# Layer-normalised attention, then a top-1 expert feed-forward on sorted tokens

A Trainium2 kernel in raw Bass, and a series of changes to it. Each change is traced through the code, then its result is given.

The kernel works in explicit blocks for five engines, with semaphores as the only order between them and with `Fori` loops whose wait targets depend on the loop counter. Per batch it normalises `X`, forms queries and keys, splits each into three bf16 parts and writes these to `q_rows` and `k_rows`; 64 units (batch and head) are then loaded through four slots of `QA` and `KA`. For each unit the tensor engine makes scores in `SC` for the row maximum and transposed scores in `ST` for the exponential; the vector engine reduces the maximum, the pool engine splits it into `mparts`, and it returns as three extra contraction rows of `QA`. The pipeline runs two units ahead: `scores` of unit `u + 2` is issued while unit `u` is weighed. After the output projection, tokens are gated, sorted into 39 tiles of 128 rows by expert, run through a two-slot weight ring, and gathered back for the residual sum.

## The inputs

The reference program's inputs, by name, type and shape:

~~~text
L0_attn_x: float32 [4, 1024, 128]
L0_attn_Wq: float32 [128, 128]
L0_attn_bq: float32 [128]
L0_attn_Wk: float32 [128, 128]
L0_attn_bk: float32 [128]
L0_attn_Wv: float32 [128, 128]
L0_attn_bv: float32 [128]
L0_attn_Wo: float32 [128, 128]
L0_attn_bo: float32 [128]
L0_ffn_centroids: float32 [8, 128]
L0_ffn_ln_g: float32 [8, 128]
L0_ffn_ln_b: float32 [8, 128]
L0_ffn_w1: float32 [8, 128, 512]
L0_ffn_b1: float32 [8, 512]
L0_ffn_w2: float32 [8, 512, 128]
L0_ffn_b2: float32 [8, 128]
~~~

## The kernel

This version passes the check below.

~~~python
import concourse.bass as bass
import concourse.mybir as mybir
from contextlib import ExitStack
F32 = mybir.dt.float32
BF16 = mybir.dt.bfloat16
I32 = mybir.dt.int32
ALU = mybir.AluOpType
ACT = mybir.ActivationFunctionType
AX = mybir.AxisListType
P = 128
B, S, D = 4, 1024, 128
H = 16
DK = D // H
E, F = 8, 512
EPS = 1e-5
TPB = S // P
T = B * TPB
NU = B * H
NPAIR = NU // 2
PARTS = 3
ROWS = PARTS * PARTS * DK
SROWS = ROWS + PARTS
SLOTS = 4
QUADS = NU // SLOTS
VC = 32
QUART = S // 4
HALF = 512
FC = F // P
SORTED = T + E - 1
SCALE = float(DK) ** -0.5
def ge(eng, sem, value):
    if isinstance(value, int) and value <= 0:
        return
    eng.wait_ge(sem, value)
def bare(eng, held, *waits):
    waits = [(s, v) for s, v in waits if not (isinstance(v, int) and v <= 0)]
    waits = [(s, v if isinstance(v, int) else eng.to_reg(v)) for s, v in waits]
    eng.wait_ge(*held)
    for s, v in waits:
        eng.wait_ge(s, v)
def chain(eng, sem, base=0):
    n = [0]
    def step(ins):
        n[0] += 1
        ins.then_inc(sem, 1)
        eng.wait_ge(sem, base + n[0])
    step.count = n
    return step
def build(nc, x, Wq, bq, Wk, bk, Wv, bv, Wo, bo, cent, ln_g, ln_b, w1, b1, w2, b2, out):
    ctx = ExitStack()
    with ctx:
        def sb(name, shape, dt=F32):
            return ctx.enter_context(nc.sbuf_tensor(name, shape, dt))
        def sem(name):
            return ctx.enter_context(nc.semaphore(name))
        q_rows = nc.dram_tensor("q_rows", (B, P, PARTS * PARTS * S), BF16, kind="Internal").ap()
        k_rows = nc.dram_tensor("k_rows", (B, P, PARTS * PARTS * S), BF16, kind="Internal").ap()
        q_unit = q_rows.rearrange("b (h d) (r s) -> (b h) (d r) s", d=DK, s=S)
        k_unit = k_rows.rearrange("b (h d) (r s) -> (b h) (d r) s", d=DK, s=S)
        sorted_x = nc.dram_tensor("sorted_x", (SORTED * P, D), F32, kind="Internal").ap()
        sorted_y = nc.dram_tensor("sorted_y", (SORTED * P, D), F32, kind="Internal").ap()
        wq_s, wk_s, wv_s, wo_s = (sb(n, [P, D]) for n in ("wq_s", "wk_s", "wv_s", "wo_s"))
        bq_s, bk_s = sb("bq_s", [P, 1]), sb("bk_s", [P, 1])
        bv_s, bo_s = sb("bv_s", [1, D]), sb("bo_s", [1, D])
        cent_s, centT = sb("cent_s", [E, D]), sb("centT", [P, E])
        gb_s, gbT = sb("gb_s", [2 * E, D]), sb("gbT", [P, 2 * E])
        b1_s, b1T = sb("b1_s", [E * FC, P]), sb("b1T", [P, E * FC])
        b2_s = sb("b2_s", [1, E * D])
        w1_s, w2_s = sb("w1_s", [P, E * F]), sb("w2_s", [P, E * F])
        ident, identb = sb("ident", [P, P]), sb("identb", [P, P], BF16)
        ones_row = sb("ones_row", [1, P])
        before = sb("before", [P, P], BF16)
        onesb = sb("onesb", [P, P], BF16)
        zeros = sb("zeros", [P, D])
        X = sb("X", [P, T, D])
        Vall = sb("Vall", [P, NU * TPB * DK])
        A = sb("A", [P, T, D])
        U2 = sb("U2", [P, T, D])
        XN = sb("XN", [P, T, D])
        stats, mv = sb("stats", [P, TPB, 6]), sb("mv", [P, TPB, 2])
        rstd, vpe, root, newt = (sb(n, [P, TPB]) for n in ("rstd", "vpe", "root", "newt"))
        xnT = sb("xnT", [P, S])
        full = sb("full", [P, 2, S])
        rest = sb("rest", [P, 2, S])
        parts = sb("parts", [P, 2, PARTS, S], BF16)
        QA, KA = sb("QA", [P, SLOTS, S], BF16), sb("KA", [P, SLOTS, S], BF16)
        Vst = sb("Vst", [P, SLOTS, TPB, VC])
        probs = sb("probs", [P, 2, S])
        max2 = sb("max2", [P, 2, TPB, 2])
        negmax, mrest = sb("negmax", [P, TPB]), sb("mrest", [P, 2, TPB])
        mparts = sb("mparts", [P, PARTS, TPB], BF16)
        shiftT = sb("shiftT", [PARTS * TPB, SLOTS, P], BF16)
        O_s = sb("O_s", [P, QUART])
        rec = sb("rec", [P, TPB, 2])
        aff, eq = sb("aff", [P, T, E]), sb("eq", [P, T, E])
        top, alpha, pick = sb("top", [P, T]), sb("alpha", [P, T]), sb("pick", [P, T])
        first_w = sb("first_w", [P, E])
        hot, hotb = sb("hot", [P, T, E]), sb("hotb", [P, T, E], BF16)
        tot, cum = sb("tot", [P, E, T]), sb("cum", [P, E, T])
        zrow = sb("zrow", [P, E * T])
        cnt, cnti = sb("cnt", [P, E]), sb("cnti", [P, E], I32)
        padded, ends, start = sb("padded", [P, E]), sb("ends", [P, E]), sb("start", [P, E])
        cstart = sb("cstart", [P, E])
        place, slot_f, slot_i = sb("place", [P, T, E]), sb("slot_f", [P, T]), sb("slot_i", [P, T], I32)
        tile_at, tile_cmp = sb("tile_at", [P, SORTED]), sb("tile_cmp", [P, SORTED, E])
        tile_ef, tile_e = sb("tile_ef", [P, SORTED]), sb("tile_e", [P, SORTED], I32)
        xs = sb("xs", [P, 2, D])
        xsT = sb("xsT", [P, 2, P])
        w1r, w2r = full[:, :, 0:F], full[:, :, F:2 * F]
        gbr, b1r, b2r = sb("gbr", [P, 2, 2]), sb("b1r", [P, 2, FC]), sb("b2r", [1, 2, D])
        hT = rest[:, :, 0:F]
        ys = sb("ys", [P, 2, D])
        yg = U2
        ST = [ctx.enter_context(nc.psum_tensor(f"ST{i}", [P, S], F32)) for i in range(2)]
        SC = [ctx.enter_context(nc.psum_tensor(f"SC{i}", [P, HALF], F32)) for i in range(2)]
        OB = ctx.enter_context(nc.psum_tensor("OB", [P, HALF], F32))
        MB = ctx.enter_context(nc.psum_tensor("MB", [P, HALF], F32))
        MT = MB[0:PARTS * TPB, 2 * P:2 * P + P // 2].bitcast(BF16)
        x_in, w_in, ffn_in = sem("x_in"), sem("w_in"), sem("ffn_in")
        consts, table_in, table_T, table_out = sem("consts"), sem("table_in"), sem("table_T"), sem("table_out")
        pool_step, dve_step, act_step = sem("pool_step"), sem("dve_step"), sem("act_step")
        var_ok, root_ok = sem("var_ok"), sem("root_ok")
        normed, xnT_ps, xnT_sb = sem("normed"), sem("xnT_ps"), sem("xnT_sb")
        qk_ps, v_ps, full_ok, v_ok = sem("qk_ps"), sem("v_ps"), sem("full_ok"), sem("v_ok")
        part1, rest1, part2, part3, rows_out = (sem(n) for n in ("part1", "rest1", "part2", "part3", "rows_out"))
        qk_loaded = [sem(f"qk_loaded{j}") for j in range(SLOTS)]
        shift_loaded = [sem(f"shift_loaded{j}") for j in range(SLOTS)]
        s_written, s_read = sem("s_written"), sem("s_read")
        st_written, p_ready, pv_done = sem("st_written"), sem("p_ready"), sem("pv_done")
        v_ready, max_ready, mparts_ready = sem("v_ready"), sem("max_ready"), sem("mparts_ready")
        mT_written, mT_copied = sem("mT_written"), sem("mT_copied")
        o_copied, o_transposed, o_rec, o_normed = (sem(n) for n in ("o_copied", "o_transposed", "o_rec", "o_normed"))
        a_ps, a_sb, y_ps, x1_ok = sem("a_ps"), sem("a_sb"), sem("y_ps"), sem("x1_ok")
        u_ok, u_ps, u_sb, aff_ps, aff_ok, xn_ok = (sem(n) for n in ("u_ok", "u_ps", "u_sb", "aff_ps", "aff_ok", "xn_ok"))
        res_ok, gate_ok, hot_ok, rank_ps, slots_ok = (sem(n) for n in ("res_ok", "gate_ok", "hot_ok", "rank_ps", "slots_ok"))
        zeroed, scattered = sem("zeroed"), sem("scattered")
        xs_in = [sem(f"xs_in{i}") for i in range(2)]
        ys_out = [sem(f"ys_out{i}") for i in range(2)]
        xs_ps, xs_sb, ring_ok, h_ps, h_act, h_dve, f_ps, f_sb = (
            sem(n) for n in ("xs_ps", "xs_sb", "ring_ok", "h_ps", "h_act", "h_dve", "f_ps", "f_sb"))
        gathered, final_ok, out_done = sem("gathered"), sem("final_ok"), sem("out_done")
        W_LOADS, FFN_LOADS, CONSTS = 8, 7, 11
        TABLES = 3
        block = ctx.enter_context(nc.Block())
        @block.sync
        def _(sp):
            sp.dma_start(X[:], x.rearrange("b (t p) d -> p (b t) d", p=P)).then_inc(x_in, 16)
            for dst, src in ((wq_s, Wq), (wk_s, Wk), (wv_s, Wv), (wo_s, Wo)):
                sp.dma_start(dst[:], src).then_inc(w_in, 16)
            for dst, src in ((bq_s, bq), (bk_s, bk)):
                sp.dma_start(dst[:], src.rearrange("(p a) -> p a", a=1)).then_inc(w_in, 16)
            for dst, src in ((bv_s, bv), (bo_s, bo)):
                sp.dma_start(dst[:], src.rearrange("(a n) -> a n", a=1)).then_inc(w_in, 16)
            sp.dma_start(cent_s[:], cent).then_inc(ffn_in, 16)
            sp.dma_start(gb_s[0:E, :], ln_g).then_inc(ffn_in, 16)
            sp.dma_start(gb_s[E:2 * E, :], ln_b).then_inc(ffn_in, 16)
            sp.dma_start(b1_s[:], b1.rearrange("e (c p) -> (e c) p", p=P)).then_inc(ffn_in, 16)
            sp.dma_start(b2_s[:], b2.rearrange("e d -> (e d)").rearrange("(a n) -> a n", a=1)).then_inc(ffn_in, 16)
            sp.dma_start(w1_s[:].rearrange("p (e f) -> p e f", e=E), w1.rearrange("e p f -> p e f")).then_inc(ffn_in, 16)
            sp.dma_start(w2_s[:].rearrange("p (e c d) -> p e c d", e=E, c=FC),
                         w2.rearrange("e (c p) d -> p e c d", p=P)).then_inc(ffn_in, 16)
            with sp.Fori(0, B) as b:
                sp.wait_ge(part3, 2 * b + 2)
                for i in range(PARTS):
                    sp.dma_start(q_rows[bass.ds(b, 1), :, i * PARTS * S:(i + 1) * PARTS * S]
                                 .rearrange("a p (j s) -> (a p) j s", j=PARTS),
                                 parts[:, 0, i].unsqueeze(1).to_broadcast([P, PARTS, S])).then_inc(rows_out, 16)
                sp.dma_start(k_rows[bass.ds(b, 1)].rearrange("a p (i n) -> (a p) i n", i=PARTS),
                             parts[:, 1].rearrange("p j s -> p (j s)").unsqueeze(1).to_broadcast([P, PARTS, PARTS * S])
                             ).then_inc(rows_out, 16)
            sp.wait_ge(rows_out, 16 * (PARTS + 1) * B)
            sp.wait_ge(consts, CONSTS)
            def load(n, j):
                ge(sp, st_written, TPB * (n - SLOTS + 1))
                sp.dma_start(QA[0:ROWS, j], q_unit[bass.ds(n, 1)].rearrange("a r s -> (a r) s")).then_inc(qk_loaded[j], 16)
                sp.dma_start(KA[0:ROWS, j], k_unit[bass.ds(n, 1)].rearrange("a r s -> (a r) s")).then_inc(qk_loaded[j], 16)
            def shift(n, j):
                sp.wait_ge(mT_copied, n + 1)
                for i in range(PARTS):
                    sp.dma_start(QA[ROWS + i:ROWS + i + 1, j, :].rearrange("a (t q) -> a t q", t=TPB),
                                 shiftT[TPB * i:TPB * (i + 1), j, :]).then_inc(shift_loaded[j], 16)
            for n in range(SLOTS):
                load(n, n)
            shift(0, 0)
            def slot(u, j, last=False):
                if not (last and j > 0) and not (isinstance(u, int) and u == 0):
                    load(u + 3, (j + 3) % SLOTS)
                if not (last and j == SLOTS - 1):
                    shift(u + 1, (j + 1) % SLOTS)
            for j in range(SLOTS):
                slot(j, j)
            with sp.Fori(1, QUADS - 1) as q:
                for j in range(SLOTS):
                    slot(q * SLOTS + j, j)
            for j in range(SLOTS):
                slot(NU - SLOTS + j, j, last=True)
            sp.wait_ge(scattered, 16 * T)
            def load_x(n, i):
                ge(sp, xs_ps, n - 1)
                sp.dma_start(xs[:, i], sorted_x[bass.ds(n * P, P), :]).then_inc(xs_in[i], 16)
            def store_y(n, i):
                sp.wait_ge(f_sb, n + 1)
                sp.dma_start(sorted_y[bass.ds(n * P, P), :], ys[:, i]).then_inc(ys_out[i], 16)
            load_x(0, 0)
            load_x(1, 1)
            store_y(0, 0)
            load_x(2, 0)
            with sp.Fori(0, (SORTED - 3) // 2) as r:
                store_y(r * 2 + 1, 1)
                load_x(r * 2 + 3, 1)
                store_y(r * 2 + 2, 0)
                load_x(r * 2 + 4, 0)
            assert SORTED % 2 == 1
            store_y(SORTED - 2, 1)
            store_y(SORTED - 1, 0)
            for b in range(B):
                sp.wait_ge(final_ok, b + 1)
                sp.dma_start(out[b].rearrange("(t p) d -> p t d", p=P), yg[:, b * TPB:(b + 1) * TPB]).then_inc(out_done, 16)
            sp.wait_ge(out_done, 16 * B)
            for i in range(2):
                sp.wait_ge(ys_out[i], 16 * ((SORTED + 1 - i) // 2))
            sp.wait_ge(zeroed, 16 * SORTED)
        @block.gpsimd
        def _(pool):
            nc.gpsimd.memset(ident[:], 0.0).then_inc(pool_step, 1)
            nc.gpsimd.memset(identb[:], 0.0).then_inc(pool_step, 1)
            nc.gpsimd.memset(before[:], 1.0).then_inc(pool_step, 1)
            nc.gpsimd.memset(Vst[:], 0.0).then_inc(pool_step, 1)
            nc.gpsimd.memset(ones_row[:], 1.0).then_inc(consts, 1)
            nc.gpsimd.memset(onesb[:], 1.0).then_inc(consts, 1)
            nc.gpsimd.memset(zeros[:], 0.0).then_inc(consts, 1)
            nc.gpsimd.memset(zrow[:], 0.0).then_inc(consts, 1)
            nc.gpsimd.iota(first_w[:], [[-1, E]], base=E, channel_multiplier=0,
                           allow_small_or_imprecise_dtypes=True).then_inc(consts, 1)
            nc.gpsimd.iota(tile_at[:], [[P, SORTED]], base=0, channel_multiplier=0,
                           allow_small_or_imprecise_dtypes=True).then_inc(consts, 1)
            pool.wait_ge(pool_step, 4)
            for m in (ident, identb):
                nc.gpsimd.affine_select(out=m[:], in_=m[:], compare_op=ALU.not_equal, fill=1.0, base=0,
                                        pattern=[[-1, P]], channel_multiplier=1).then_inc(consts, 1)
            nc.gpsimd.affine_select(out=before[:], in_=before[:], compare_op=ALU.is_gt, fill=0.0, base=0,
                                    pattern=[[1, P]], channel_multiplier=-1).then_inc(consts, 1)
            for j in range(SLOTS):
                last = nc.gpsimd.memset(Vst[:, j, :, 2 * DK + j % 2:2 * DK + j % 2 + 1], 1.0)
                last.then_inc(consts if j == SLOTS - 1 else pool_step, 1)
            with pool.Fori(0, B) as b:
                for i in range(2):
                    pool.wait_ge(part1, 2 * b + 1 + i)
                    nc.gpsimd.tensor_tensor(rest[:, i], full[:, i], parts[:, i, 0], ALU.subtract).then_inc(rest1, 1)
                for i in range(2):
                    pool.wait_ge(part2, 2 * b + 1 + i)
                    nc.gpsimd.tensor_tensor(parts[:, i, 2], rest[:, i], parts[:, i, 1], ALU.subtract).then_inc(part3, 1)
            for n in range(SORTED):
                pool.dma_start(sorted_x[n * P:(n + 1) * P, :], zeros[:]).then_inc(zeroed, 16)
            pool.wait_ge(v_ok, 2 * B)
            MSTEPS = 3
            def unit(n, j):
                bare(pool, (v_ok, 2 * B), (pv_done, TPB * (n - SLOTS + 1)))
                nc.gpsimd.tensor_copy(Vst[:, j, :, (j % 2) * DK:(j % 2 + 1) * DK],
                                      Vall[:, bass.ds(n * (TPB * DK), TPB * DK)].rearrange("p (t d) -> p t d", d=DK)
                                      ).then_inc(v_ready, 1)
                bare(pool, (v_ok, 2 * B), (max_ready, n + 1), (mT_written, n))
                step = chain(pool, pool_step, POOL0 + n * MSTEPS)
                step(nc.gpsimd.tensor_copy(mparts[:, 0], negmax[:]))
                nc.gpsimd.tensor_tensor(mrest[:, 0], negmax[:], mparts[:, 0], ALU.subtract).then_inc(pool_step, 1)
                step.count[0] += 1
                bare(pool, (v_ok, 2 * B), (pool_step, POOL0 + n * MSTEPS + step.count[0]))
                step(nc.gpsimd.tensor_copy(mparts[:, 1], mrest[:, 0]))
                nc.gpsimd.tensor_tensor(mparts[:, 2], mrest[:, 0], mparts[:, 1], ALU.subtract).then_inc(mparts_ready, 1)
                assert step.count[0] == MSTEPS
            POOL0 = 4 + SLOTS - 1
            for j in range(SLOTS):
                unit(j, j)
            with pool.Fori(1, QUADS) as q:
                for j in range(SLOTS):
                    unit(q * SLOTS + j, j)
            with pool.Fori(0, B) as b:
                pool.wait_ge(u_ok, b + 1)
                nc.gpsimd.tensor_tensor(X[:, bass.ds(b * TPB, TPB)], X[:, bass.ds(b * TPB, TPB)],
                                        U2[:, bass.ds(b * TPB, TPB)], ALU.add).then_inc(res_ok, 1)
            pool.wait_ge(zeroed, 16 * SORTED)
            pool.wait_ge(slots_ok, 2)
            for t in range(T):
                pool.indirect_dma_start(sorted_x, bass.IndirectOffsetOnAxis(slot_i[:, t:t + 1], 0),
                                        XN[:, t], None).then_inc(scattered, 16)
            def expert(n, i):
                bare(pool, (slots_ok, 2), (f_ps, n - 1))
                e = pool.value_load(tile_e[0:1, bass.ds(n, 1)], min_val=0, max_val=E - 1)
                nc.gpsimd.tensor_copy(gbr[:, i], gbT[:].rearrange("p (k e) -> p k e", k=2)[:, :, bass.ds(e, 1)]
                                      .rearrange("p k a -> p (k a)"))
                nc.gpsimd.tensor_copy(w1r[:, i], w1_s[:, bass.ds(e * F, F)])
                nc.gpsimd.tensor_copy(b1r[:, i], b1T[:, bass.ds(e * FC, FC)])
                nc.gpsimd.tensor_copy(b2r[:, i], b2_s[:, bass.ds(e * D, D)])
                nc.gpsimd.tensor_copy(w2r[:, i], w2_s[:, bass.ds(e * F, F)]).then_inc(ring_ok, 1)
            pool.wait_ge(table_out, TABLES)
            pool.wait_ge(ffn_in, 16 * FFN_LOADS)
            expert(0, 0)
            expert(1, 1)
            expert(2, 0)
            with pool.Fori(0, (SORTED - 3) // 2) as r:
                expert(r * 2 + 3, 1)
                expert(r * 2 + 4, 0)
            for i in range(2):
                pool.wait_ge(ys_out[i], 16 * ((SORTED + 1 - i) // 2))
            for t in range(T):
                pool.indirect_dma_start(yg[:, t], None, sorted_y,
                                        bass.IndirectOffsetOnAxis(slot_i[:, t:t + 1], 0)).then_inc(gathered, 16)
        @block.scalar
        def _(act):
            act.wait_ge(w_in, 16 * W_LOADS)
            with act.Fori(0, B) as b:
                act.wait_ge(var_ok, b + 1)
                nc.scalar.activation(root[:], vpe[:], ACT.Sqrt).then_inc(root_ok, 1)
                for c in range(2):
                    act.wait_ge(xnT_ps, 2 * b + c + 1)
                    nc.scalar.activation(xnT[:, c * HALF:(c + 1) * HALF], SC[c][:], ACT.Copy).then_inc(xnT_sb, 1)
                for i, bias in enumerate((bq_s, bk_s)):
                    act.wait_ge(qk_ps, 2 * b + i + 1)
                    act.wait_ge(part3, 2 * b)
                    act.wait_ge(rows_out, b * (16 * (PARTS + 1)))
                    nc.scalar.activation(full[:, i], ST[i][:], ACT.Identity, bias=bias[:]).then_inc(full_ok, 1)
                    act.wait_ge(full_ok, 2 * b + i + 1)
                    nc.scalar.activation(parts[:, i, 0], full[:, i], ACT.Copy).then_inc(part1, 1)
                for c, bank in enumerate((OB, MB)):
                    act.wait_ge(v_ps, 2 * b + c + 1)
                    nc.scalar.activation(
                        Vall[:, bass.ds(b * (H * TPB * DK), H * TPB * DK)]
                        .rearrange("p (h t d) -> p h t d", h=H, t=TPB)[:, :, 4 * c:4 * c + 4, :]
                        .rearrange("p h t d -> p t h d"),
                        bank[:].rearrange("p (t h d) -> p t h d", t=4, h=H), ACT.Copy).then_inc(v_ok, 1)
            def exp_tile(u, i):
                act.wait_ge(st_written, u * TPB + i + 1)
                ge(act, pv_done, u * TPB + i - 1)
                nc.scalar.activation(probs[:, i % 2], ST[i % 2][:], ACT.Exp, scale=SCALE).then_inc(p_ready, 1)
            def take_o(pair):
                act.wait_ge(pv_done, (pair + 1) * (2 * TPB))
                ge(act, o_transposed, pair)
                nc.scalar.activation(O_s[:], OB[:, 0:QUART], ACT.Copy).then_inc(o_copied, 1)
            def slot(q, j):
                u = q * SLOTS + j
                exp_tile(u, 0)
                if j % 2 == 0 and not (isinstance(u, int) and u == 0):
                    take_o(q * 2 + j // 2 - 1)
                for i in range(1, TPB):
                    exp_tile(u, i)
            for j in range(SLOTS):
                slot(0, j)
            with act.Fori(1, QUADS) as q:
                for j in range(SLOTS):
                    slot(q, j)
            take_o(NPAIR - 1)
            with act.Fori(0, B) as b:
                for c in range(2):
                    act.wait_ge(a_ps, 2 * b + c + 1)
                    nc.scalar.activation(xnT[:, c * HALF:(c + 1) * HALF], SC[c][:], ACT.Copy).then_inc(a_sb, 1)
                act.wait_ge(var_ok, B + b * 2 + 1)
                nc.scalar.activation(root[:], vpe[:], ACT.Sqrt).then_inc(root_ok, 1)
                for c in range(2):
                    act.wait_ge(u_ps, 2 * b + c + 1)
                    nc.scalar.activation(xnT[:, c * HALF:(c + 1) * HALF], SC[c][:], ACT.Copy).then_inc(u_sb, 1)
                act.wait_ge(var_ok, B + b * 2 + 2)
                nc.scalar.activation(root[:], vpe[:], ACT.Sqrt).then_inc(root_ok, 1)
                act.wait_ge(aff_ps, b + 1)
                nc.scalar.activation(aff[:, bass.ds(b * TPB, TPB)],
                                     MB[:, 0:TPB * E].rearrange("p (t e) -> p t e", e=E), ACT.Copy).then_inc(aff_ok, 1)
            act.wait_ge(gate_ok, 1)
            nc.scalar.activation(alpha[:], top[:], ACT.Sigmoid).then_inc(act_step, 1)
            def tile(n, i):
                act.wait_ge(xs_ps, n + 1)
                act.wait_ge(ring_ok, n + 1)
                ge(act, h_ps, n - 1)
                nc.scalar.activation(xsT[:, i], SC[i][:, 0:P], ACT.Identity, bias=gbr[:, i, 1:2],
                                     scale=gbr[:, i, 0:1]).then_inc(xs_sb, 1)
                act.wait_ge(h_ps, n + 1)
                ge(act, f_ps, n - 1)
                for c in range(2):
                    nc.scalar.activation(hT[:, i, c * P:(c + 1) * P], ST[i][:, c * P:(c + 1) * P], ACT.Relu,
                                         bias=b1r[:, i, c:c + 1]).then_inc(h_act, 1)
            tile(0, 0)
            tile(1, 1)
            tile(2, 0)
            with act.Fori(0, (SORTED - 3) // 2) as r:
                tile(r * 2 + 3, 1)
                tile(r * 2 + 4, 0)
        @block.vector
        def _(dve):
            LN_STEPS = 8
            def norm(src, dst, base, nth):
                step = chain(dve, dve_step, base)
                for t in range(TPB):
                    last = nc.vector.bn_stats(stats[:, t], src(t))
                last.then_inc(dve_step, 1)
                step.count[0] += 1
                bare(dve, (x_in, 16), (dve_step, base + step.count[0]))
                for t in range(TPB):
                    last = nc.vector.bn_aggr(mv[:, t], stats[:, t])
                step(last)
                nc.vector.tensor_scalar(vpe[:], mv[:, :, 1], EPS, None, ALU.add).then_inc(var_ok, 1)
                dve.wait_ge(root_ok, nth + 1)
                step(nc.vector.reciprocal(rstd[:], root[:]))
                step(nc.vector.tensor_tensor(newt[:], rstd[:], rstd[:], ALU.mult))
                step(nc.vector.tensor_tensor(newt[:], newt[:], vpe[:], ALU.mult))
                step(nc.vector.tensor_scalar(newt[:], newt[:], -0.5, 1.5, ALU.mult, ALU.add))
                step(nc.vector.tensor_tensor(rstd[:], rstd[:], newt[:], ALU.mult))
                for t in range(TPB):
                    last = nc.vector.tensor_scalar(dst(t), src(t), mv[:, t, 0:1], rstd[:, t:t + 1], ALU.subtract, ALU.mult)
                step(last)
                assert step.count[0] == LN_STEPS
            def tile_of(tensor, b, t):
                return tensor[:, bass.ds(b * TPB + t, 1)].rearrange("p a d -> p (a d)")
            nc.vector.memset(KA[64:SROWS], 1.0).then_inc(consts, 1)
            dve.wait_ge(x_in, 16)
            with dve.Fori(0, B) as b:
                bare(dve, (x_in, 16), (xnT_ps, 2 * b))
                norm(lambda t: tile_of(X, b, t), lambda t: XN[:, t], b * LN_STEPS, b)
                nc.vector.tensor_copy(newt[:], rstd[:]).then_inc(normed, 1)
                for i in range(2):
                    dve.wait_ge(rest1, 2 * b + i + 1)
                    nc.vector.tensor_copy(parts[:, i, 1], rest[:, i]).then_inc(part2, 1)
            dve.wait_ge(table_T, TABLES)
            nc.vector.tensor_copy(centT[:], OB[:, 0:E]).then_inc(table_out, 1)
            nc.vector.tensor_copy(gbT[:], OB[:, 64:64 + 2 * E]).then_inc(table_out, 1)
            nc.vector.tensor_copy(b1T[:], OB[:, 128:128 + E * FC]).then_inc(table_out, 1)
            def max_tile(n, i, j):
                for c in range(2):
                    dve.wait_ge(s_written, n * (2 * TPB) + 2 * i + c + 1)
                    nc.vector.tensor_reduce(max2[:, j % 2, i, c:c + 1], SC[c][:], axis=AX.X, op=ALU.max).then_inc(s_read, 1)
            def max_end(n, j):
                dve.wait_ge(s_read, (n + 1) * (2 * TPB))
                ge(dve, mparts_ready, n)
                nc.vector.tensor_reduce(negmax[:], max2[:, j % 2], axis=AX.X, op=ALU.max, negate=True).then_inc(max_ready, 1)
            def take_shift(n, q, j):
                dve.wait_ge(mT_written, n + 1)
                ge(dve, shift_loaded[j], q * (16 * PARTS))
                nc.vector.tensor_copy(shiftT[:, j], MT).then_inc(mT_copied, 1)
            def norm_o(pair):
                dve.wait_ge(o_transposed, pair + 1)
                v = MB[:, 0:2 * P].rearrange("p (t r) -> p t r", r=VC)
                nc.vector.reciprocal(rec[:], v[:, :, 2 * DK:2 * DK + 2]).then_inc(o_rec, 1)
                dve.wait_ge(o_rec, pair + 1)
                cols = A[:].rearrange("p (b t) c -> p b t c", b=B)[
                    :, bass.ds(pair // (H // 2), 1), :, bass.ds(pair % (H // 2) * (2 * DK), 2 * DK)]
                nc.vector.tensor_tensor(
                    cols.rearrange("p a t (h d) -> p (a t) h d", h=2),
                    v[:, :, 0:2 * DK].rearrange("p t (h d) -> p t h d", h=2),
                    rec[:].unsqueeze(3).to_broadcast([P, TPB, 2, DK]), ALU.mult).then_inc(o_normed, 1)
            def slot(q, j, last=False):
                u = q * SLOTS + j
                ahead = not (last and j >= 2)
                for i in range(TPB):
                    if ahead:
                        max_tile(u + 2, i, j)
                    if i == 4 and not (last and j == SLOTS - 1):
                        take_shift(u + 1, q + (j + 1) // SLOTS, (j + 1) % SLOTS)
                    if i == 5 and j % 2 == 0 and not (isinstance(u, int) and u == 0):
                        norm_o(q * 2 + j // 2 - 1)
                if ahead:
                    max_end(u + 2, j)
            for i in range(TPB):
                max_tile(0, i, 0)
            max_end(0, 0)
            for i in range(TPB):
                max_tile(1, i, 1)
                if i == 3:
                    take_shift(0, 0, 0)
            max_end(1, 1)
            for j in range(SLOTS):
                slot(0, j)
            with dve.Fori(1, QUADS - 1) as q:
                for j in range(SLOTS):
                    slot(q, j)
            for j in range(SLOTS):
                slot(QUADS - 1, j, last=True)
            norm_o(NPAIR - 1)
            base1 = B * LN_STEPS
            with dve.Fori(0, B) as b:
                for c, bank in enumerate((OB, MB)):
                    dve.wait_ge(y_ps, 2 * b + c + 1)
                    xb = X[:, bass.ds(b * TPB + 4 * c, 4)].rearrange("p t d -> p (t d)")
                    nc.vector.tensor_tensor(xb, xb, bank[:], ALU.add).then_inc(x1_ok, 1)
                bare(dve, (x_in, 16), (x1_ok, 2 * b + 2))
                norm(lambda t: tile_of(X, b, t), lambda t: tile_of(U2, b, t), base1 + b * (2 * LN_STEPS), B + b * 2)
                nc.vector.tensor_copy(newt[:], rstd[:]).then_inc(u_ok, 1)
                norm(lambda t: tile_of(U2, b, t), lambda t: tile_of(XN, b, t), base1 + b * (2 * LN_STEPS) + LN_STEPS,
                     B + b * 2 + 1)
            step = chain(dve, dve_step, base1 + B * 2 * LN_STEPS)
            dve.wait_ge(aff_ok, B)
            step(nc.vector.tensor_reduce(top[:], aff[:], axis=AX.X, op=ALU.max))
            nc.vector.tensor_tensor(eq[:], aff[:], top[:].unsqueeze(2).to_broadcast([P, T, E]), ALU.is_ge).then_inc(gate_ok, 1)
            dve.wait_ge(gate_ok, 1)
            step(nc.vector.tensor_tensor(eq[:], eq[:], first_w[:].unsqueeze(1).to_broadcast([P, T, E]), ALU.mult))
            step(nc.vector.tensor_reduce(pick[:], eq[:], axis=AX.X, op=ALU.max))
            step(nc.vector.tensor_tensor(hot[:], eq[:], pick[:].unsqueeze(2).to_broadcast([P, T, E]), ALU.is_equal))
            nc.vector.tensor_copy(hotb[:], hot[:]).then_inc(hot_ok, 1)
            dve.wait_ge(rank_ps, 1)
            step(nc.vector.tensor_copy(tot[:], SC[1][:, 0:T * E].rearrange("p (t e) -> p e t", e=E)))
            flat = "p e t -> p (e t)"
            step(nc.vector.tensor_tensor_scan(cum[:].rearrange(flat), tot[:].rearrange(flat), zrow[:], 0.0, ALU.add, ALU.add))
            step(nc.vector.tensor_tensor(cum[:], cum[:], tot[:], ALU.subtract))
            step(nc.vector.tensor_reduce(cnt[:], tot[:], axis=AX.X, op=ALU.add))
            step(nc.vector.tensor_scalar(cnt[:], cnt[:], float(P - 1), None, ALU.add))
            step(nc.vector.tensor_copy(cnti[:], cnt[:]))
            step(nc.vector.tensor_scalar(cnti[:], cnti[:], 7, 7, ALU.logical_shift_right, ALU.logical_shift_left))
            step(nc.vector.tensor_copy(padded[:], cnti[:]))
            step(nc.vector.tensor_tensor_scan(ends[:], padded[:], zrow[:, 0:E], 0.0, ALU.add, ALU.add))
            step(nc.vector.tensor_tensor(start[:], ends[:], padded[:], ALU.subtract))
            step(nc.vector.tensor_tensor(cstart[:], start[:], cum[:, :, 0], ALU.subtract))
            step(nc.vector.tensor_tensor(cum[:], cum[:], cstart[:].unsqueeze(2).to_broadcast([P, E, T]), ALU.add))
            step(nc.vector.tensor_tensor(place[:], SC[0][:, 0:T * E].rearrange("p (t e) -> p t e", e=E),
                                         cum[:].rearrange("p e t -> p t e"), ALU.add))
            step(nc.vector.tensor_tensor(place[:], place[:], hot[:], ALU.mult))
            step(nc.vector.tensor_reduce(slot_f[:], place[:], axis=AX.X, op=ALU.add))
            nc.vector.tensor_copy(slot_i[:], slot_f[:]).then_inc(slots_ok, 1)
            step(nc.vector.tensor_tensor(tile_cmp[:], tile_at[:].unsqueeze(2).to_broadcast([P, SORTED, E]),
                                         start[:].unsqueeze(1).to_broadcast([P, SORTED, E]), ALU.is_ge))
            step(nc.vector.tensor_reduce(tile_ef[:], tile_cmp[:], axis=AX.X, op=ALU.add))
            step(nc.vector.tensor_scalar(tile_ef[:], tile_ef[:], -1.0, None, ALU.add))
            nc.vector.tensor_copy(tile_e[:], tile_ef[:]).then_inc(slots_ok, 1)
            def tile(n, i):
                dve.wait_ge(h_ps, n + 1)
                dve.wait_ge(ring_ok, n + 1)
                ge(dve, f_ps, n - 1)
                for c in range(2, FC):
                    nc.vector.tensor_scalar(hT[:, i, c * P:(c + 1) * P], ST[i][:, HALF + (c - 2) * P:HALF + (c - 1) * P],
                                            b1r[:, i, c:c + 1], 0.0, ALU.add, ALU.max).then_inc(h_dve, 1)
            def take_f(n, i, sent):
                dve.wait_ge(f_ps, n + 1)
                ge(dve, ys_out[i], sent)
                nc.vector.tensor_copy(ys[:, i], (OB, MB)[i][:, 0:D]).then_inc(f_sb, 1)
            tile(0, 0)
            tile(1, 1)
            take_f(0, 0, 0)
            tile(2, 0)
            take_f(1, 1, 0)
            with dve.Fori(0, (SORTED - 3) // 2) as r:
                tile(r * 2 + 3, 1)
                take_f(r * 2 + 2, 0, (r + 1) * 16)
                tile(r * 2 + 4, 0)
                take_f(r * 2 + 3, 1, (r + 1) * 16)
            take_f(SORTED - 1, 0, 16 * ((SORTED - 1) // 2))
            dve.wait_ge(act_step, 1)
            dve.wait_ge(res_ok, B)
            dve.wait_ge(gathered, 16 * T)
            for b in range(B):
                for t in range(b * TPB, (b + 1) * TPB):
                    last = nc.vector.scalar_tensor_tensor(yg[:, t], yg[:, t], alpha[:, t:t + 1], X[:, t], ALU.mult, ALU.add)
                last.then_inc(final_ok, 1)
        @block.tensor
        def _(pe):
            mm = nc.tensor.matmul
            pe.wait_ge(consts, CONSTS)
            pe.wait_ge(w_in, 16 * W_LOADS)
            with pe.Fori(0, B) as b:
                pe.wait_ge(normed, b + 1)
                for c in range(2):
                    pe.wait_ge(xnT_sb, 2 * b)
                    for t in range(4):
                        last = nc.tensor.transpose(SC[c][:, t * P:(t + 1) * P], XN[:, 4 * c + t], ident[:])
                    last.then_inc(xnT_ps, 1)
                pe.wait_ge(xnT_sb, 2 * b + 2)
                for i, w in enumerate((wq_s, wk_s)):
                    pe.wait_ge(full_ok, 2 * b)
                    for c in range(2):
                        last = mm(ST[i][:, c * HALF:(c + 1) * HALF], w[:], xnT[:, c * HALF:(c + 1) * HALF],
                                  start=True, stop=True)
                    last.then_inc(qk_ps, 1)
                for c, bank in enumerate((OB, MB)):
                    pe.wait_ge(v_ok, 2 * b)
                    for t in range(4):
                        o = bank[:, t * P:(t + 1) * P]
                        mm(o, xnT[:, (4 * c + t) * P:(4 * c + t + 1) * P], wv_s[:], start=True, stop=False)
                        last = mm(o, ones_row[:], bv_s[:], start=False, stop=True)
                    last.then_inc(v_ps, 1)
            pe.wait_ge(v_ok, 2 * B)
            pe.wait_ge(ffn_in, 16 * FFN_LOADS)
            for at, src in ((0, cent_s), (64, gb_s), (128, b1_s)):
                n = src.shape[0]
                nc.tensor.transpose(OB[:, at:at + n], src[:], ident[0:n, 0:n]).then_inc(table_T, 1)
            pe.wait_ge(table_out, TABLES)
            def scores(n, i, j):
                for c in range(2):
                    ge(pe, s_read, n * (2 * TPB) + 2 * i + c - 1)
                    mm(SC[c][:], QA[0:ROWS, j, i * P:(i + 1) * P], KA[0:ROWS, j, c * HALF:(c + 1) * HALF],
                       start=True, stop=True).then_inc(s_written, 1)
            def transpose_shift(n):
                pe.wait_ge(mparts_ready, n + 1)
                ge(pe, mT_copied, n)
                nc.tensor.transpose(MT, mparts[:].rearrange("p i t -> p (i t)"), identb[:]).then_inc(mT_written, 1)
            def scores_T(u, i, j):
                ge(pe, p_ready, u * TPB + i - 1)
                for c in range(2):
                    last = mm(ST[i % 2][:, c * HALF:(c + 1) * HALF], KA[0:SROWS, j, i * P:(i + 1) * P],
                              QA[0:SROWS, j, c * HALF:(c + 1) * HALF], start=True, stop=True)
                last.then_inc(st_written, 1)
            def weigh(u, i, j):
                pe.wait_ge(p_ready, u * TPB + i + 1)
                if i == 0:
                    pe.wait_ge(v_ready, u + 1)
                for g in range(4):
                    last = mm(OB[g * VC:(g + 1) * VC, 0:QUART], Vst[:, j, i, :],
                              probs[:, i % 2, g * QUART:(g + 1) * QUART],
                              start=(i == 0 and j % 2 == 0), stop=(i == TPB - 1 and j % 2 == 1))
                last.then_inc(pv_done, 1)
            def transpose_o(pair):
                pe.wait_ge(o_copied, pair + 1)
                ge(pe, o_normed, pair)
                for c in range(2):
                    last = nc.tensor.transpose(MB[:, c * P:(c + 1) * P], O_s[:, c * P:(c + 1) * P], ident[:])
                last.then_inc(o_transposed, 1)
            def slot(q, j, last=False):
                u = q * SLOTS + j
                first = isinstance(u, int) and u == 0
                pe.wait_ge(shift_loaded[j], (q + 1) * (16 * PARTS))
                for i in range(TPB):
                    scores_T(u, i, j)
                    if i > 0:
                        if i == 1 and j % 2 == 0:
                            ge(pe, o_copied, q * 2 + j // 2)
                        weigh(u, i - 1, j)
                    elif not first:
                        weigh(u - 1, TPB - 1, (j - 1) % SLOTS)
                    if not (last and j >= 2):
                        if i == 0:
                            pe.wait_ge(qk_loaded[(j + 2) % SLOTS], (q + (j + 2) // SLOTS + 1) * 32)
                        scores(u + 2, i, (j + 2) % SLOTS)
                    if i == 3 and not (last and j == SLOTS - 1):
                        transpose_shift(u + 1)
                    if i == 4 and j % 2 == 0 and not first:
                        pe.wait_ge(mT_copied, u + 2)
                        transpose_o(q * 2 + j // 2 - 1)
            pe.wait_ge(qk_loaded[0], 32)
            for i in range(TPB):
                scores(0, i, 0)
            pe.wait_ge(qk_loaded[1], 32)
            for i in range(TPB):
                scores(1, i, 1)
                if i == 3:
                    transpose_shift(0)
            for j in range(SLOTS):
                slot(0, j)
            with pe.Fori(1, QUADS - 1) as q:
                for j in range(SLOTS):
                    slot(q, j)
            for j in range(SLOTS):
                slot(QUADS - 1, j, last=True)
            weigh(NU - 1, TPB - 1, SLOTS - 1)
            transpose_o(NPAIR - 1)
            pe.wait_ge(o_normed, NPAIR)
            for b in range(B):
                for c in range(2):
                    ge(pe, u_sb, 2 * b)
                    for t in range(4):
                        qt = 4 * c + t
                        last = nc.tensor.matmul(SC[c][:, t * P:(t + 1) * P], A[:, b * TPB + (qt % 2) * 4 + qt // 2], ident[:],
                                                is_transpose=True, start=True, stop=True)
                    last.then_inc(a_ps, 1)
                ge(pe, aff_ok, b)
                ge(pe, x1_ok, 2 * b)
                pe.wait_ge(a_sb, 2 * b + 2)
                for c, bank in enumerate((OB, MB)):
                    for t in range(4):
                        o = bank[:, t * P:(t + 1) * P]
                        mm(o, xnT[:, (4 * c + t) * P:(4 * c + t + 1) * P], wo_s[:], start=True, stop=False)
                        last = mm(o, ones_row[:], bo_s[:], start=False, stop=True)
                    last.then_inc(y_ps, 1)
                pe.wait_ge(u_ok, b + 1)
                for c in range(2):
                    for t in range(4):
                        last = nc.tensor.transpose(SC[c][:, t * P:(t + 1) * P], U2[:, b * TPB + 4 * c + t], ident[:])
                    last.then_inc(u_ps, 1)
                pe.wait_ge(u_sb, 2 * b + 2)
                for t in range(TPB):
                    last = mm(MB[:, t * E:(t + 1) * E], xnT[:, t * P:(t + 1) * P], centT[:], start=True, stop=True)
                last.then_inc(aff_ps, 1)
            pe.wait_ge(hot_ok, 1)
            mm(SC[0][:, 0:T * E], before[:], hotb[:].rearrange("p t e -> p (t e)"), start=True, stop=True)
            mm(SC[1][:, 0:T * E], onesb[:], hotb[:].rearrange("p t e -> p (t e)"), start=True, stop=True).then_inc(rank_ps, 1)
            pe.wait_ge(slots_ok, 1)
            def take_x(n, i, loaded):
                pe.wait_ge(xs_in[i], loaded)
                ge(pe, xs_sb, n - 1)
                nc.tensor.transpose(SC[i][:, 0:P], xs[:, i], ident[:]).then_inc(xs_ps, 1)
            def hidden(n, i):
                pe.wait_ge(xs_sb, n + 1)
                pe.wait_ge(ring_ok, n + 1)
                ge(pe, h_act, 2 * (n - 1))
                ge(pe, h_dve, 2 * (n - 1))
                for c in range(FC):
                    o = c * P if c < 2 else HALF + (c - 2) * P
                    last = mm(ST[i][:, o:o + P], w1r[:, i, c * P:(c + 1) * P], xsT[:, i], start=True, stop=True)
                last.then_inc(h_ps, 1)
            def project(n, i):
                pe.wait_ge(h_act, 2 * (n + 1))
                pe.wait_ge(h_dve, 2 * (n + 1))
                ge(pe, f_sb, n - 1)
                o = (OB, MB)[i][:, 0:D]
                for c in range(FC):
                    mm(o, hT[:, i, c * P:(c + 1) * P], w2r[:, i, c * D:(c + 1) * D], start=(c == 0), stop=False)
                mm(o, ones_row[:], b2r[:, i], start=False, stop=True).then_inc(f_ps, 1)
            take_x(0, 0, 16)
            hidden(0, 0)
            take_x(1, 1, 16)
            hidden(1, 1)
            project(0, 0)
            take_x(2, 0, 32)
            hidden(2, 0)
            project(1, 1)
            with pe.Fori(0, (SORTED - 3) // 2) as r:
                take_x(r * 2 + 3, 1, r * 16 + 32)
                hidden(r * 2 + 3, 1)
                project(r * 2 + 2, 0)
                take_x(r * 2 + 4, 0, r * 16 + 48)
                hidden(r * 2 + 4, 0)
                project(r * 2 + 3, 1)
            project(SORTED - 1, 0)
_INS = ['L0_attn_x', 'L0_attn_Wq', 'L0_attn_bq', 'L0_attn_Wk', 'L0_attn_bk', 'L0_attn_Wv', 'L0_attn_bv', 'L0_attn_Wo',
        'L0_attn_bo', 'L0_ffn_centroids', 'L0_ffn_ln_g', 'L0_ffn_ln_b', 'L0_ffn_w1', 'L0_ffn_b1', 'L0_ffn_w2', 'L0_ffn_b2']
def kernel(**inputs):
    import numpy as _np
    import concourse.bacc as _bacc
    from concourse import mybir as _mybir
    from concourse.bass_utils import run_bass_kernel_spmd as _run
    nc = _bacc.Bacc("TRN2", target_bir_lowering=False, num_devices=1)
    arrays, args = {}, []
    for name in _INS:
        a = _np.ascontiguousarray(inputs[name])
        arrays[f"in_{name}"] = a
        args.append(nc.dram_tensor(f"in_{name}", a.shape, _mybir.dt.from_np(a.dtype), kind="ExternalInput").ap())
    out = nc.dram_tensor("out_y", inputs["L0_attn_x"].shape, _mybir.dt.float32, kind="ExternalOutput").ap()
    build(nc, *args, out)
    r = _run(nc, [arrays], core_ids=[0])
    return r.results[0]["out_y"]
~~~

## The check

Each version is built for the chip and then run in the instruction-level simulator with its race detector on. The run must end, and the outputs must be finite and agree with the reference within bounds. A version can fail by a data race (a PSUM bank conflict among them), a semaphore race, a deadlock, NaN or inf, wrong values, a read of memory that it has not written, or a refusal by the build. The simulator fills memory that was never written with NaN and refuses most reads of bytes that still belong to an earlier tile.

## Change 1, to the kernel above

~~~diff
--- before.py
+++ after.py
@@ -86,7 +86,7 @@
         QA, KA = sb("QA", [P, SLOTS, S], BF16), sb("KA", [P, SLOTS, S], BF16)
         Vst = sb("Vst", [P, SLOTS, TPB, VC])
         probs = sb("probs", [P, 2, S])
-        max2 = sb("max2", [P, 2, TPB, 2])
+        max2 = sb("max2", [P, TPB, 2])
         negmax, mrest = sb("negmax", [P, TPB]), sb("mrest", [P, 2, TPB])
         mparts = sb("mparts", [P, PARTS, TPB], BF16)
         shiftT = sb("shiftT", [PARTS * TPB, SLOTS, P], BF16)
@@ -421,14 +421,14 @@
             nc.vector.tensor_copy(centT[:], OB[:, 0:E]).then_inc(table_out, 1)
             nc.vector.tensor_copy(gbT[:], OB[:, 64:64 + 2 * E]).then_inc(table_out, 1)
             nc.vector.tensor_copy(b1T[:], OB[:, 128:128 + E * FC]).then_inc(table_out, 1)
-            def max_tile(n, i, j):
+            def max_tile(n, i):
                 for c in range(2):
                     dve.wait_ge(s_written, n * (2 * TPB) + 2 * i + c + 1)
-                    nc.vector.tensor_reduce(max2[:, j % 2, i, c:c + 1], SC[c][:], axis=AX.X, op=ALU.max).then_inc(s_read, 1)
-            def max_end(n, j):
+                    nc.vector.tensor_reduce(max2[:, i, c:c + 1], SC[c][:], axis=AX.X, op=ALU.max).then_inc(s_read, 1)
+            def max_end(n):
                 dve.wait_ge(s_read, (n + 1) * (2 * TPB))
                 ge(dve, mparts_ready, n)
-                nc.vector.tensor_reduce(negmax[:], max2[:, j % 2], axis=AX.X, op=ALU.max, negate=True).then_inc(max_ready, 1)
+                nc.vector.tensor_reduce(negmax[:], max2[:], axis=AX.X, op=ALU.max, negate=True).then_inc(max_ready, 1)
             def take_shift(n, q, j):
                 dve.wait_ge(mT_written, n + 1)
                 ge(dve, shift_loaded[j], q * (16 * PARTS))
@@ -449,21 +449,20 @@
                 ahead = not (last and j >= 2)
                 for i in range(TPB):
                     if ahead:
-                        max_tile(u + 2, i, j)
+                        max_tile(u + 2, i)
                     if i == 4 and not (last and j == SLOTS - 1):
                         take_shift(u + 1, q + (j + 1) // SLOTS, (j + 1) % SLOTS)
                     if i == 5 and j % 2 == 0 and not (isinstance(u, int) and u == 0):
                         norm_o(q * 2 + j // 2 - 1)
                 if ahead:
-                    max_end(u + 2, j)
+                    max_end(u + 2)
             for i in range(TPB):
-                max_tile(0, i, 0)
-            max_end(0, 0)
+                max_tile(0, i)
+            max_end(0)
+            take_shift(0, 0, 0)
             for i in range(TPB):
-                max_tile(1, i, 1)
-                if i == 3:
-                    take_shift(0, 0, 0)
-            max_end(1, 1)
+                max_tile(1, i)
+            max_end(1)
             for j in range(SLOTS):
                 slot(0, j)
             with dve.Fori(1, QUADS - 1) as q:
~~~

`max2` shrinks from two buffers to one, and the vector block's `take_shift(0, 0, 0)` moves ahead of unit 1's `max_tile` calls. Two things are to be checked: whether each `max_end(n)` has finished reading `max2` before `max_tile(n + 1, 0)` overwrites it, and whether `transpose_shift(0)` can raise `mT_written` with only unit 0's `s_read` increments posted.

`max_end(0)` reads the only `max2` and raises `max_ready` to 1. The next vector instruction, from `take_shift(0, 0, 0)`, waits for `mT_written` at 1, which needs `mparts_ready` and so that `max_ready`; `max_tile(1, 0)` therefore cannot overwrite `max2` early. Between `max_end(1)` and `max_tile(2, 0)` only `s_written` is waited for, which does not count the read. That pair has no semaphore of its own, but execution stops before it.

On the tensor engine `transpose_shift(0)` is issued inside the loop over `scores(1, i, 1)`, after `i == 3`. Its matmuls wait for `s_read` at 16 + 2i + c - 1. Unit 0's eight `max_tile` calls post 16. So `i` = 0 passes with targets 15 and 16, and `i` = 1, `c` = 0 needs 17.

Increment 17 comes from `max_tile(1, 0)`, which now stands behind `take_shift(0, 0, 0)` on the vector queue. `take_shift` needs `mT_written` at 1, that needs `transpose_shift(0)`, and that stands behind the matmul waiting for 17. The circle is closed. `mT_copied` stays 0, the shift rows of unit 0 are never loaded, and no transposed scores follow.

Verdict: it deadlocks.

Result: the version deadlocked.

~~~text
DeadlockException: Deadlock detected!
simulate(): machine quiescent with 53 timeline(s) still parked — deadlock:
  core 0 I-1059: parked on SemWait { wait: SyncWait { sync_type: semaphore, id: 134, ant_name: Some("st_written"), wait_mode: sem_ge_imm, wait_value: Some(1), wait_reg: None }, receive_overhead_ns: 8 }
  core 0 I-1061: parked on DeviceAcquire { device: Engine { engine: Activation, component: WAIT_STAGE }, role: OTHER, parts: DeviceParts { mask: 65535, mode: 0 } }
  core 0 I-1063: parked on DeviceAcquire { device: Engine { engine: Activation, component: WAIT_STAGE }, role: OTHER, parts: DeviceParts { mask: 65535, mode: 0 } }
  core 0 I-107: parked on SemWait { wait: SyncWait { sync_type: semaphore, id: 141, ant_name: Some("mT_copied"), wait_mode: sem_ge_imm, wait_value: Some(1), wait_reg: None }, receive_overhead_ns: 0 }
[cut]
~~~

## Change 2, to the kernel above

~~~diff
--- before.py
+++ after.py
@@ -284,7 +284,8 @@
                 pool.indirect_dma_start(sorted_x, bass.IndirectOffsetOnAxis(slot_i[:, t:t + 1], 0),
                                         XN[:, t], None).then_inc(scattered, 16)
             def expert(n, i):
-                bare(pool, (slots_ok, 2), (f_ps, n - 1))
+                pool.wait_ge(slots_ok, 2)
+                ge(pool, f_ps, n - 1)
                 e = pool.value_load(tile_e[0:1, bass.ds(n, 1)], min_val=0, max_val=E - 1)
                 nc.gpsimd.tensor_copy(gbr[:, i], gbT[:].rearrange("p (k e) -> p k e", k=2)[:, :, bass.ds(e, 1)]
                                       .rearrange("p k a -> p (k a)"))
@@ -391,7 +392,8 @@
                     last = nc.vector.bn_stats(stats[:, t], src(t))
                 last.then_inc(dve_step, 1)
                 step.count[0] += 1
-                bare(dve, (x_in, 16), (dve_step, base + step.count[0]))
+                dve.wait_ge(x_in, 16)
+                dve.wait_ge(dve_step, base + step.count[0])
                 for t in range(TPB):
                     last = nc.vector.bn_aggr(mv[:, t], stats[:, t])
                 step(last)
~~~

In `expert` and `norm`, a `bare` call becomes plain waits on the same semaphores and targets, with loop-dependent targets computed at their own waits. Two things are to be checked: whether `expert` overwrites ring slot `i` only after `f_ps` reaches `n - 1`, and whether `bn_aggr` reads `stats` only after the `dve_step` increment of the last `bn_stats`.

`expert(n, i)` refills the slot that tile `n - 2` used. `project(k, i)` raises `f_ps` once, on its last matmul, so `f_ps` at `n - 1` means tiles 0 to `n - 2` are projected. By the Trainium skill, "PSUM — Partial Sum Buffer", matmuls complete in program order, so all reads of `w1r`, `w2r` and `b2r` for that tile are over. `project` itself waited for `h_act` and `h_dve` at 2(k + 1), so `gbr` and `b1r` have been read too. For `n` = 0 and 1 the target is -1 or 0 and `ge` returns: no tile has used either slot, and `full`, which `w1r` and `w2r` alias, was last read before `part3` was complete, long before `slots_ok` reaches 2. For `n` = 2 it is 1, and in the loop it is r * 2 + 2 and r * 2 + 3. No slot is overwritten early.

In `norm` each call raises `dve_step` eight times, matching `LN_STEPS`, so the count on entry is `base`. Only the last of eight `bn_stats` carries an increment, and the vector queue is strict FIFO. `step.count[0]` is 1 at the wait, so the target is `base + 1`, met by that increment alone. `x_in` already stands at 16. `bn_aggr` therefore reads finished `stats`.

Verdict: it passes the check.

Result: the version passed the check.

## Change 3, to the kernel above

~~~diff
--- before.py
+++ after.py
@@ -19,7 +19,7 @@
 NPAIR = NU // 2
 PARTS = 3
 ROWS = PARTS * PARTS * DK
-SROWS = ROWS + PARTS
+SHIFT = 96
 SLOTS = 4
 QUADS = NU // SLOTS
 VC = 32
@@ -139,7 +139,7 @@
         xs_ps, xs_sb, ring_ok, h_ps, h_act, h_dve, f_ps, f_sb = (
             sem(n) for n in ("xs_ps", "xs_sb", "ring_ok", "h_ps", "h_act", "h_dve", "f_ps", "f_sb"))
         gathered, final_ok, out_done = sem("gathered"), sem("final_ok"), sem("out_done")
-        W_LOADS, FFN_LOADS, CONSTS = 8, 7, 11
+        W_LOADS, FFN_LOADS, CONSTS = 8, 7, 12
         TABLES = 3
         block = ctx.enter_context(nc.Block())
         @block.sync
@@ -177,7 +177,7 @@
             def shift(n, j):
                 sp.wait_ge(mT_copied, n + 1)
                 for i in range(PARTS):
-                    sp.dma_start(QA[ROWS + i:ROWS + i + 1, j, :].rearrange("a (t q) -> a t q", t=TPB),
+                    sp.dma_start(QA[SHIFT + i:SHIFT + i + 1, j, :].rearrange("a (t q) -> a t q", t=TPB),
                                  shiftT[TPB * i:TPB * (i + 1), j, :]).then_inc(shift_loaded[j], 16)
             for n in range(SLOTS):
                 load(n, n)
@@ -308,7 +308,7 @@
         @block.scalar
         def _(act):
             act.wait_ge(w_in, 16 * W_LOADS)
-            with act.Fori(0, B) as b:
+            def batch(b):
                 act.wait_ge(var_ok, b + 1)
                 nc.scalar.activation(root[:], vpe[:], ACT.Sqrt).then_inc(root_ok, 1)
                 for c in range(2):
@@ -316,8 +316,8 @@
                     nc.scalar.activation(xnT[:, c * HALF:(c + 1) * HALF], SC[c][:], ACT.Copy).then_inc(xnT_sb, 1)
                 for i, bias in enumerate((bq_s, bk_s)):
                     act.wait_ge(qk_ps, 2 * b + i + 1)
-                    act.wait_ge(part3, 2 * b)
-                    act.wait_ge(rows_out, b * (16 * (PARTS + 1)))
+                    ge(act, part3, 2 * b)
+                    ge(act, rows_out, b * (16 * (PARTS + 1)))
                     nc.scalar.activation(full[:, i], ST[i][:], ACT.Identity, bias=bias[:]).then_inc(full_ok, 1)
                     act.wait_ge(full_ok, 2 * b + i + 1)
                     nc.scalar.activation(parts[:, i, 0], full[:, i], ACT.Copy).then_inc(part1, 1)
@@ -328,6 +328,9 @@
                         .rearrange("p (h t d) -> p h t d", h=H, t=TPB)[:, :, 4 * c:4 * c + 4, :]
                         .rearrange("p h t d -> p t h d"),
                         bank[:].rearrange("p (t h d) -> p t h d", t=4, h=H), ACT.Copy).then_inc(v_ok, 1)
+            batch(0)
+            with act.Fori(1, B) as b:
+                batch(b)
             def exp_tile(u, i):
                 act.wait_ge(st_written, u * TPB + i + 1)
                 ge(act, pv_done, u * TPB + i - 1)
@@ -408,15 +411,19 @@
                 assert step.count[0] == LN_STEPS
             def tile_of(tensor, b, t):
                 return tensor[:, bass.ds(b * TPB + t, 1)].rearrange("p a d -> p (a d)")
-            nc.vector.memset(KA[64:SROWS], 1.0).then_inc(consts, 1)
+            nc.vector.memset(KA[64:P], 1.0).then_inc(consts, 1)
+            nc.vector.memset(QA[64:P], 0.0).then_inc(consts, 1)
             dve.wait_ge(x_in, 16)
-            with dve.Fori(0, B) as b:
+            def batch(b):
                 bare(dve, (x_in, 16), (xnT_ps, 2 * b))
                 norm(lambda t: tile_of(X, b, t), lambda t: XN[:, t], b * LN_STEPS, b)
                 nc.vector.tensor_copy(newt[:], rstd[:]).then_inc(normed, 1)
                 for i in range(2):
                     dve.wait_ge(rest1, 2 * b + i + 1)
                     nc.vector.tensor_copy(parts[:, i, 1], rest[:, i]).then_inc(part2, 1)
+            batch(0)
+            with dve.Fori(1, B) as b:
+                batch(b)
             dve.wait_ge(table_T, TABLES)
             nc.vector.tensor_copy(centT[:], OB[:, 0:E]).then_inc(table_out, 1)
             nc.vector.tensor_copy(gbT[:], OB[:, 64:64 + 2 * E]).then_inc(table_out, 1)
@@ -550,10 +557,10 @@
             mm = nc.tensor.matmul
             pe.wait_ge(consts, CONSTS)
             pe.wait_ge(w_in, 16 * W_LOADS)
-            with pe.Fori(0, B) as b:
+            def batch(b):
                 pe.wait_ge(normed, b + 1)
                 for c in range(2):
-                    pe.wait_ge(xnT_sb, 2 * b)
+                    ge(pe, xnT_sb, 2 * b)
                     for t in range(4):
                         last = nc.tensor.transpose(SC[c][:, t * P:(t + 1) * P], XN[:, 4 * c + t], ident[:])
                     last.then_inc(xnT_ps, 1)
@@ -565,12 +572,15 @@
                                   start=True, stop=True)
                     last.then_inc(qk_ps, 1)
                 for c, bank in enumerate((OB, MB)):
-                    pe.wait_ge(v_ok, 2 * b)
+                    ge(pe, v_ok, 2 * b)
                     for t in range(4):
                         o = bank[:, t * P:(t + 1) * P]
                         mm(o, xnT[:, (4 * c + t) * P:(4 * c + t + 1) * P], wv_s[:], start=True, stop=False)
                         last = mm(o, ones_row[:], bv_s[:], start=False, stop=True)
                     last.then_inc(v_ps, 1)
+            batch(0)
+            with pe.Fori(1, B) as b:
+                batch(b)
             pe.wait_ge(v_ok, 2 * B)
             pe.wait_ge(ffn_in, 16 * FFN_LOADS)
             for at, src in ((0, cent_s), (64, gb_s), (128, b1_s)):
@@ -580,7 +590,7 @@
             def scores(n, i, j):
                 for c in range(2):
                     ge(pe, s_read, n * (2 * TPB) + 2 * i + c - 1)
-                    mm(SC[c][:], QA[0:ROWS, j, i * P:(i + 1) * P], KA[0:ROWS, j, c * HALF:(c + 1) * HALF],
+                    mm(SC[c][:], QA[0:SHIFT, j, i * P:(i + 1) * P], KA[0:SHIFT, j, c * HALF:(c + 1) * HALF],
                        start=True, stop=True).then_inc(s_written, 1)
             def transpose_shift(n):
                 pe.wait_ge(mparts_ready, n + 1)
@@ -589,8 +599,8 @@
             def scores_T(u, i, j):
                 ge(pe, p_ready, u * TPB + i - 1)
                 for c in range(2):
-                    last = mm(ST[i % 2][:, c * HALF:(c + 1) * HALF], KA[0:SROWS, j, i * P:(i + 1) * P],
-                              QA[0:SROWS, j, c * HALF:(c + 1) * HALF], start=True, stop=True)
+                    last = mm(ST[i % 2][:, c * HALF:(c + 1) * HALF], KA[:, j, i * P:(i + 1) * P],
+                              QA[:, j, c * HALF:(c + 1) * HALF], start=True, stop=True)
                 last.then_inc(st_written, 1)
             def weigh(u, i, j):
                 pe.wait_ge(p_ready, u * TPB + i + 1)
~~~

The shift rows move to partition 96, the score contractions widen to 96 and 128 rows over filled padding, and three engines peel their first batch. Two things are to be checked: whether every padding row in `QA` and `KA` is written before use and adds nothing to either score, and whether `batch(0)`'s integer wait targets, `full_ok` at 0 included, are accepted and order the same work.

`ROWS` is 72. `load` fills rows 0 to 71 of both tensors, and `shift` fills `QA` rows 96 to 98. The vector block sets `KA[64:P]` to 1.0 and `QA[64:P]` to 0.0 over all four slots, each with one `consts` increment. The pool block gives ten, so the total is 12, the new `CONSTS`. `sp` waits for it before the first `load` and `pe` before its first matmul, and nothing later writes rows 72 to 95 or 99 to 127. In `scores`, rows 72 to 95 add 0 times 1. In `scores_T`, rows 72 to 95 and 99 to 127 do the same, and rows 96 to 98 multiply the shift by 1. `scores` stops below 96, so it never meets the `shift` write.

In `batch(0)` the targets of `part3`, `rows_out`, `xnT_sb` and `v_ok` are integer 0, where `ge` returns; `bare` drops `xnT_ps` at 0. `pe.wait_ge(full_ok, 2 * b)` becomes a wait for 0, a legal target that a semaphore meets at once, as the runtime loop's first pass did. `Fori(1, B)` keeps 2b and 64b for the other three batches, so the order of work is unchanged.

Verdict: it passes the check.

Result: the version passed the check.
